# A change to a kernel

A Trainium2 kernel in raw Bass. Each change is traced through the code before it is run; then its result is given, and at the end why.

## The inputs

The reference program's inputs, by name, type and shape:

~~~text
x: float32 [4096, 128]
adj: float32 [4096, 4096]
L0_gnn_W: float32 [128, 256]
L0_gnn_b: float32 [128]
L1_gnn_W: float32 [128, 128]
L1_gnn_b: float32 [128]
L2_gnn_W_msg: float32 [128, 128]
L2_gnn_b_msg: float32 [128]
L2_gnn_W_ih: float32 [384, 128]
L2_gnn_W_hh: float32 [384, 128]
L2_gnn_b_ih: float32 [384]
L2_gnn_b_hh: float32 [384]
L3_gnn_W1: float32 [128, 128]
L3_gnn_b1: float32 [128]
L3_gnn_W2: float32 [128, 128]
L3_gnn_b2: float32 [128]
~~~

## The kernel

This version passes the check below. Parts that the changes do not touch are left out, as marked.

~~~python
import concourse.bass as bass
from concourse import mybir
from collections import namedtuple
from contextlib import ExitStack
P = 128
N = 4096
BLK = 512
TPB = BLK // P
NB = N // BLK
NT = N // P
UK = 2
HALVES = TPB // UK
UNITS = NB * HALVES
SLOTS = 10
STAGED = 6
BANKS = 4
TOPK = 4
GSLOTS = 8
(IDENT, W_SELF, W_NEIGH, W_L1, W_MSG, W_IR, W_IZ, W_IN, W_HR, W_HZ, W_HN, W_LAP1, W_LAP2,
 ROW_L1, ROW_LAP1, ROW_LAP2) = range(16)
(C_L0, C_MSG, C_IR, C_IZ, C_IN, C_HR, C_HZ, C_HN) = range(8)
PACK = 16 * P + 8
Visit = namedtuple("Visit", "n b u feeds split")
Pending = namedtuple("Pending", "us engine p b name")
SPLIT_US, WHOLE_US = 1.38, 1.73
LEAD = {"PE": 0, "ACT": 4, "DVE": 3}
CHAIN = {
    0: (("ACT", "move_out", 0.3), ("PE", "mix", 1.5), ("ACT", "mix_out", 3.0), ("PE", "natural", 4.5),
        ("DVE", "degrees", 6.0), ("ACT", "degree_roots", 6.0), ("DVE", "residual", 7.5), ("ACT", "roots", 8.5),
        ("DVE", "normalise", 8.5), ("PE", "h_transposes", 11.5), ("ACT", "rectify", 12.0), ("PE", "operand", 13.0),
        ("ACT", "operand_out", 13.5), ("DVE", "operand_rest", 20.0)),
    1: (("DVE", "add_out", 0.3), ("ACT", "move_out", 0.3), ("PE", "natural", 1.8), ("DVE", "l1_rows", 3.5),
        ("ACT", "squares", 6.0), ("DVE", "square_floor", 7.5), ("ACT", "norms", 8.0), ("DVE", "residual", 9.5),
        ("ACT", "roots", 12.5), ("DVE", "normalise", 12.5), ("PE", "h_transposes", 15.3), ("ACT", "rectify", 17.3),
        ("PE", "operand", 18.0), ("ACT", "operand_out", 19.3), ("DVE", "operand_rest", 19.8)),
    2: (("DVE", "add_out", 0.3), ("ACT", "move_out", 4.5), ("PE", "gates_rz", 5.8), ("ACT", "sigmoids", 9.5),
        ("PE", "gates_n", 10.0), ("DVE", "reset", 12.5), ("ACT", "candidate", 15.5), ("DVE", "update", 15.5),
        ("PE", "natural", 21.2), ("DVE", "residual", 23.8), ("ACT", "roots", 26.0), ("DVE", "normalise", 26.0),
        ("PE", "h_transposes", 28.8), ("ACT", "rectify", 28.8), ("PE", "operand", 31.0),
        ("ACT", "operand_out", 33.5), ("DVE", "operand_rest", 35.0)),
    3: (("DVE", "add_out", 0.3), ("ACT", "move_out", 0.3), ("PE", "natural", 1.8), ("DVE", "lap_rows", 3.0),
        ("PE", "z_transposes", 5.5), ("ACT", "z_out", 6.5), ("ACT", "squares", 7.0), ("DVE", "z_rest", 7.2),
        ("DVE", "square_parts", 9.0), ("PE", "square_row", 11.0), ("ACT", "aug_out", 12.0)),
}
STAGGER = {0: 11.0, 1: 16.0, 2: 14.0, 3: 9.0}
OWN_US = {0: 4.0, 1: 1.9, 2: 7.9, 3: 1.8}
FILL = 6
WHOLE_BESIDE_SCANS = tuple(range(UNITS))
WHOLE_LAST = (7, 15)
LAST_US, NEAR_US, NEAR_FIRST = 1.5, 6.1, 9.0
class Plan:
    def __init__(self):
        self.visits, self.due = [], {"PE": {}, "ACT": {}, "DVE": {}}
        self.rank, self.spans, self.at_hand = {}, {}, {}
        self.us, self.begun, self.pending = 0.0, 0.0, []
        left = {(p, b): set(range(NB)) for p in range(4) for b in range(NB)}
        for p in range(4):
            order = list(range(NB)) if p % 2 == 0 else list(range(NB))[::-1]
            newest, early, filled = order[0], 0, 0
            while p and filled < FILL:
                b = order[early]
                early, filled = early + 1, filled + len(left[p, b] - {newest})
                for kb in sorted(left[p, b] - {newest}):
                    self.visit(p, b, kb, left, False)
            for b in order[:early]:
                if newest in left[p, b]:
                    self.visit(p, b, newest, left, False)
                self.finish(p, b)
            for b in order[early:]:
                while left[p, b]:
                    self.visit(p, b, self.next_of(p, b, left), left, p < 3)
                if (p + 1, b, p) in self.spans:
                    self.pending.append(Pending(self.us + (3.3, 0.3, 12.0)[p], "ACT", p + 1, b, "part_out"))
                self.finish(p, b)
        self.rows_end = len(self.visits)
        self.place(0.0, flush=True)
        for n in range(UNITS * NB):
            b, j = n // UNITS, n % UNITS
            u = j if b else (NB - 1 - j // HALVES) * HALVES + j % HALVES
            self.visits.append(Visit(len(self.visits), b, u, (4,), j not in (WHOLE_BESIDE_SCANS, WHOLE_LAST)[b > 0]))
            self.spans.setdefault((4, b, 4), [len(self.visits) - 1, 0])[1] = len(self.visits) - 1
        opened = sorted(self.spans, key=lambda g: (self.spans[g][0], g[0]))
        self.bank = {g: i % BANKS for i, g in enumerate(opened)}
        self.bank_before = {g: opened[i - BANKS] for i, g in enumerate(opened) if i >= BANKS}
        self.near_due = {}
        for t in range(NT):
            at = min(UNITS + int((NEAR_FIRST + NEAR_US * t) / LAST_US), UNITS * NB)
            self.near_due.setdefault(self.rows_end + at, []).append(t)
        self.split_count, n = {}, 0
        for v in self.visits:
            self.split_count[v.n], n = n, n + v.split
        self.moved, self.added = {}, {}
        for at in sorted(self.due["ACT"]):
            for name, p, b in self.due["ACT"][at]:
                if name in ("move_out", "part_out"):
                    self.moved[name, p, b] = len(self.moved) + 1
        for at in sorted(self.due["DVE"]):
            for name, p, b in self.due["DVE"][at]:
                if name == "add_out":
                    self.added[p, b] = len(self.added) + 1
        for b in range(NB):
            self.moved["move_out", 4, b] = len(self.moved) + 1
    def next_of(self, p, b, left):
        now = len(self.visits)
        fresh = [kb for kb in left[p, b] if p == 3 or (p, kb) not in self.rank]
        ready = [kb for kb in left[p, b] if self.at_hand.get((p + 1, kb), now + 1) <= now]
        return min(fresh) if fresh else min(ready, key=lambda kb: self.rank[p, kb]) if ready else \
            min(left[p, b], key=lambda kb: self.rank[p, kb])
    def visit(self, p, b, kb, left, may_share):
        if p and (p, kb) not in self.at_hand:
            self.place(0.0, flush=True)
        share = may_share and kb in left[p + 1, b] and self.at_hand.get((p + 1, kb), 1 << 20) <= len(self.visits)
        feeds = (p, p + 1) if share else (p,)
        for half in range(HALVES):
            n = len(self.visits)
            self.visits.append(Visit(n, b, kb * HALVES + half, feeds, p > 0 or share))
            for q in feeds:
                self.spans.setdefault((q, b, p), [n, n])[1] = n
            self.us += len(feeds) * SPLIT_US if p > 0 or share else WHOLE_US
            self.place(self.us)
        for q in feeds:
            left[q, b].discard(kb)
    def place(self, until, flush=False):
        now, kept = len(self.visits) - 1, []
        for s in sorted(self.pending):
            if s.us <= until or flush:
                at = now if flush else now + LEAD[s.engine]
                at = max(at, max(self.due[s.engine], default=0))
                self.due[s.engine].setdefault(at, []).append((s.name, s.p, s.b))
                if s.name == "operand_rest":
                    self.at_hand[s.p + 1, s.b] = at + 1
            else:
                kept.append(s)
        self.pending = kept
    def finish(self, p, b):
        self.rank[p, b] = sum(1 for q, _ in self.rank if q == p)
        begin = max(self.us, self.begun + STAGGER[p]) if self.rank[p, b] else self.us
        self.begun = begin
        for engine, name, after in CHAIN[p]:
            if name in ("add_out", "move_out"):
                if p in (0, 2) and name == "move_out" or (name == "add_out") == ((p, b, p - 1) in self.spans):
                    self.pending.append(Pending(self.us + after, engine, p, b, name))
            else:
                self.pending.append(Pending(begin + after, engine, p, b, name))
        self.us += OWN_US[p]
PLAN = Plan()
class Steps:
    def __init__(self, eng, sem):
        self.eng, self.sem, self.n = eng, sem, 0
    def add(self, ins):
        ins.then_inc(self.sem, 1)
        self.n += 1
    def settle(self):
        self.eng.wait_ge(self.sem, self.n)
def gnn_stack(nc, x_in, at_in, pack_in, scaled_rows, out):
    fp32, bf16, u32, r32 = mybir.dt.float32, mybir.dt.bfloat16, mybir.dt.uint32, mybir.dt.float32r
    ALU, ACT = mybir.AluOpType, mybir.ActivationFunctionType
    ctx = ExitStack()
    with ctx:
        def sb(name, shape, dt=fp32):
            return ctx.enter_context(nc.sbuf_tensor(name, shape, dt))
        def sem(name):
            return ctx.enter_context(nc.semaphore(name))
        place = [(nc.sbuf_base + 31) // 32 * 32]
        def at(name, shape, dt, offset):
            return nc.alloc_sbuf_tensor_at(name, shape, dt, offset=offset)
        def take(name, kib):
            place[0] += kib * 1024
            ctx.enter_context(nc.sbuf_tensor(name, [P, kib * 256], fp32))
            return place[0] - kib * 1024
        even, odd_at, ring_at = take("area_even", 32), take("area_odd", 32), take("area_ring", 4 * SLOTS)
        a_at, b_at, hi_at = take("area_a", 16), take("area_b", 16), take("area_hi", 4 * STAGED)
        G_hi = [at("G_even_hi", [P, NB, TPB, P], r32, even), at("G_odd_hi", [P, NB, TPB, P], r32, odd_at)]
        G_lo = [at("G_even_lo", [P, NB, TPB, P], r32, even + 16384),
                at("G_odd_lo", [P, NB, TPB, P], r32, odd_at + 16384)]
        z_lo = at("z_lo", [P, NB, BLK], r32, even)
        scores = [at("scores0", [P, N], fp32, hi_at), at("scores1", [P, N], fp32, even + 16384)]
        near = at("near", [P, TPB, P], fp32, even)
        landing = at("landing", [P, GSLOTS, TOPK, P], fp32, even + 16384)
        ring = at("ring", [P, SLOTS, UK, BLK], fp32, ring_at)
        A_lo = at("A_lo", [P, SLOTS, UK, BLK], r32, ring_at)
        in_a = at("in_a", [P, NB, BLK], fp32, a_at)
        G_last = at("G_last", [P, NB, TPB, P], fp32, a_at)
        in_b = at("in_b", [P, NB, BLK], fp32, b_at)
        z_hi = at("z_hi", [P, NB, BLK], r32, b_at)
        G_first = at("G_first", [P, NB, TPB, P], fp32, b_at)
        X = sb("X", [P, NB, TPB, P])
        A_hi = at("A_hi", [P, STAGED, UK, BLK], r32, hi_at)
        pack = sb("pack", [P, PACK])
        colsum = sb("colsum", [P, TPB, BLK])
        gate_r, new, gate_z, cand = (colsum[:, i, :] for i in range(4))
        rows_T = sb("rows_T", [P, 2, BLK])
        nat = sb("nat", [P, TPB, P])
        folded = nat[:, :, :].rearrange("p t f -> p (t f)")
        hn = sb("hn", [P, TPB, P])
        hTs = sb("hTs", [P, BLK])
        stats = sb("stats", [P, 2, TPB, 6])
        meanvar = sb("meanvar", [P, 2, TPB, 2])
        std = sb("std", [P, 2, TPB])
        rstd = sb("rstd", [P, TPB])
        first_scale = sb("first_scale", [P, 2, TPB])
        first_bias = sb("first_bias", [P, 2, TPB])
        degree = sb("degree", [P, NB, TPB])
        deg_pair = sb("deg_pair", [P, 2, TPB])
        deg_root = sb("deg_root", [P, 2, TPB])
        inv_root = sb("inv_root", [P, NB, 2, TPB])
        ssum = sb("ssum", [P, TPB])
        norm = sb("norm", [P, TPB])
        neg_sq = sb("neg_sq", [P, NT])
        sq_aug = colsum[0:3, :, :].bitcast(bf16).rearrange("p t (b n) -> p (t b) n", n=BLK)
        sq_cols = sb("sq_cols", [P, TPB])
        sq_parts = sb("sq_parts", [P, TPB, 3], bf16)
        sq_rest = sb("sq_rest", [P, 2, TPB])
        ident16 = sb("ident16", [P, P], bf16)
        ones3 = sb("ones3", [3, P], bf16)
        ones = sb("ones", [P, 1])
        eps_ln = sb("eps_ln", [P, 1])
        eps_d2 = sb("eps_d2", [P, 1])
        gate_bias = sb("gate_bias", [P, 2])
        warm = sb("warm", [P, 1])
        best = rows_T[:, 0, 0:NT * 8].rearrange("p (t e) -> p t e", e=8)
        best_at = sb("best_at", [P, NT, 8], u32)
        simil = sb("simil", [P, NT, TOPK])
        deg2 = sb("deg2", [P, NT])
        root2 = sb("root2", [P, NT])
        d2inv = sb("d2inv", [P, NT])
        ps = ctx.enter_context(nc.psum_tensor("ps", [P, 8, BLK], fp32))
        TB, GB, AUX = 4, 5, 6
        w = lambda i: pack[:, i * P:(i + 1) * P]
        col = lambda i: pack[:, 16 * P + i:16 * P + i + 1]
        ident = w(IDENT)
        flat = lambda t, b: t[:, b, :, :].rearrange("p t f -> p (t f)")
        wide = lambda t: t[:, :, :].rearrange("p t f -> p (t f)")
        sums_of = lambda p, b: (in_a, in_b, in_b)[p - 1][:, b, :]
        pack_loaded, rest_loaded, consts_set = sem("pack_loaded"), sem("rest_loaded"), sem("consts_set")
        x_loaded = [sem(f"x_loaded{b}") for b in range(NB)]
        at_loaded = [sem(f"at_loaded{s}") for s in range(SLOTS)]
        used, summed = sem("used"), sem("summed")
        upper_ready, lower_ready = sem("upper_ready"), sem("lower_ready")
        moved, added = sem("moved"), sem("added")
        first_scaled, first_ready, firsthi_ready, firstlo_ready = (
            sem("first_scaled"), sem("first_ready"), sem("firsthi_ready"), sem("firstlo_ready"))
        mix_full, mixed = sem("mix_full"), sem("mixed")
        nat_full = sem("nat_full")
        stats_ready, std_ready, hn_ready = sem("stats_ready"), sem("std_ready"), sem("hn_ready")
        hT_full, hTs_ready, g_full, g_ready = sem("hT_full"), sem("hTs_ready"), sem("g_full"), sem("g_ready")
        ghi_ready = sem("ghi_ready")
        raw_full, raw_ready = sem("raw_full"), sem("raw_ready")
        colsum_ready, degree_full = sem("colsum_ready"), sem("degree_full")
        pair_ready, root_ready, inv_ready = sem("pair_ready"), sem("root_ready"), sem("inv_ready")
        v_ready, ss_ready, ssmax_ready, norm_ready = sem("v_ready"), sem("ss_ready"), sem("ssmax_ready"), sem("norm_ready")
        rz_full, rz_ready, n_full, t_ready, n_ready, u_ready = (
            sem("rz_full"), sem("rz_ready"), sem("n_full"), sem("t_ready"), sem("n_ready"), sem("u_ready"))
        z_ready, zT_full, zhi_ready, zlo_ready = sem("z_ready"), sem("zT_full"), sem("zhi_ready"), sem("zlo_ready")
        sqparts_ready, sqrow_full, aug_ready = sem("sqparts_ready"), sem("sqrow_full"), sem("aug_ready")
        half_full, half_out, scanned = sem("half_full"), sem("half_out"), sem("scanned")
        clamp_ready, dist_ready, simil_ready, deg2_ready, root2_ready = (
            sem("clamp_ready"), sem("dist_ready"), sem("simil_ready"), sem("deg2_ready"), sem("root2_ready"))
        last_ready, lasthi_ready, lastlo_ready = sem("last_ready"), sem("lasthi_ready"), sem("lastlo_ready")
        zss_ready, negsq_ready = sem("zss_ready"), sem("negsq_ready")
        d2_ready, scaled_ready = sem("d2_ready"), sem("scaled_ready")
        rows_stored = sem("rows_stored")
        gathered = [sem(f"gathered{s}") for s in range(GSLOTS)]
        weighted, x_final, out_stored = sem("weighted"), sem("x_final"), sem("out_stored")
        bias_ready, dve_step = sem("bias_ready"), sem("dve_step")
        rank = PLAN.rank
        nth = lambda p, b: NB * p + rank[p, b] + 1
        nth_h = lambda p, b: NB * (p + 1) + rank[p, b] + 1
        nth_hn = lambda p, b: NB * p + rank[p, b] + 1
        nth_in = lambda p, b: rank[p, b] + 1
        in_order = lambda p: sorted(range(NB), key=lambda b: rank[p, b])
        loaded_value = lambda n: 16 * (n // SLOTS + 1)
        row_end = lambda p, b: PLAN.spans[p, b, p][1] + 1
        slot_of = lambda v: PLAN.split_count[v.n] % STAGED
        seek_blocks = in_order(3)
        seek = [TPB * b + n for b in seek_blocks for n in range(TPB)]
        first_hT = (TB, GB)
        block = ctx.enter_context(nc.Block())
        @block.sync
        def _(sp):
            def load_x(b):
                sp.dma_start(X[:, b, :, :], x_in[:, b, :, :]).then_inc(x_loaded[b], 16)
            def load_unit(v):
                s = v.n % SLOTS
                if v.n >= SLOTS:
                    sp.wait_ge(used, v.n - SLOTS + 1)
                    if v.n - SLOTS < NB * UNITS:
                        sp.wait_ge(summed, v.n - SLOTS + 1)
                sp.dma_start(ring[:, s, :, :], at_in[v.b, v.u, :, :, :]).then_inc(at_loaded[s], 16)
            def send(b):
                sp.wait_ge(x_final, b + 1)
                sp.dma_start(out[b, :, :, :], X[:, b, :, :]).then_inc(out_stored, 16)
            sent = 0
            load_x(0)
            load_unit(PLAN.visits[0])
            sp.dma_start(pack[:, 0:3 * P], pack_in[:, 0:3 * P]).then_inc(pack_loaded, 16)
            load_x(1)
            for v in PLAN.visits[1:NB - 2]:
                load_unit(v)
                load_x(v.n + 1)
            load_x(NB - 1)
            for v in PLAN.visits[NB - 2:SLOTS]:
                load_unit(v)
            sp.dma_start(pack[:, 3 * P:PACK], pack_in[:, 3 * P:PACK]).then_inc(rest_loaded, 16)
            for v in PLAN.visits[SLOTS:]:
                load_unit(v)
                for t in PLAN.near_due.get(v.n - SLOTS - 2, ()):
                    if t % TPB == TPB - 1:
                        send(t // TPB)
                        sent += 1
            for b in range(sent, NB):
                send(b)
            sp.wait_ge(out_stored, 16 * NB)
        @block.tensor
        def _(pe):
            mm = nc.tensor.matmul
            def begin(q, b, p):
                g = (q, b, p)
                if g in PLAN.bank_before:
                    r, c, at_p = PLAN.bank_before[g]
                    if r > at_p:
                        pe.wait_ge(moved, PLAN.moved["part_out", r, c])
                    elif (r, c) in PLAN.added:
                        pe.wait_ge(added, PLAN.added[r, c])
                    else:
                        pe.wait_ge(moved, PLAN.moved["move_out", r, c])
            def operand_of(v, q, p):
                kb = v.u // HALVES
                if q == 0 and v.split:
                    pe.wait_ge(firstlo_ready, kb + 1)
                elif q == 0:
                    pe.wait_ge(first_ready, kb + 1)
                elif q < 4:
                    pe.wait_ge(g_ready, nth_h(q - 1, kb) - NB)
                elif v.b == 0:
                    pe.wait_ge(lastlo_ready if v.split else last_ready, NB - kb)
                else:
                    pe.wait_ge(lastlo_ready, NB)
            def visit(v):
                p, s, kb = v.feeds[0], v.n % SLOTS, v.u // HALVES
                for q in v.feeds:
                    if PLAN.spans[q, v.b, p][0] == v.n:
                        begin(q, v.b, p)
                    if v.u % HALVES == 0:
                        operand_of(v, q, p)
                if v.split:
                    pe.wait_ge(lower_ready, PLAN.split_count[v.n] + 1)
                else:
                    pe.wait_ge(at_loaded[s], loaded_value(v.n))
                for q in v.feeds:
                    acc, odd = ps[:, PLAN.bank[q, v.b, p], :], 1 if q == 4 else q % 2
                    first, last = PLAN.spans[q, v.b, p]
                    for k in range(UK):
                        t = v.u % HALVES * UK + k
                        start, stop = v.n == first and k == 0, v.n == last and k == UK - 1
                        if v.split:
                            hi, lo = A_hi[:, slot_of(v), k, :], A_lo[:, s, k, :]
                            mm(acc, G_hi[odd][:, kb, t, :], hi, start=start, stop=False)
                            mm(acc, G_hi[odd][:, kb, t, :], lo, start=False, stop=False)
                            done = mm(acc, G_lo[odd][:, kb, t, :], hi, start=False, stop=stop)
                        else:
                            G = G_first if q == 0 else G_last
                            done = mm(acc, G[:, kb, t, :], ring[:, s, k, :], start=start, stop=stop)
                done.then_inc(used, 1)
            def natural(p, b):
                if p == 0:
                    degree_sums(b)
                if p == 2:
                    pe.wait_ge(u_ready, nth_in(p, b))
                    if rank[p, b]:
                        pe.wait_ge(raw_ready, rank[p, b])
                    src = cand
                elif p in (0, 4):
                    if p == 0:
                        pe.wait_ge(mixed, nth_in(0, b))
                    else:
                        pe.wait_ge(moved, PLAN.moved["move_out", p, b])
                    src = rows_T[:, (b if p == 4 else rank[p, b]) % 2, :]
                else:
                    if (p, b) in PLAN.added:
                        pe.wait_ge(added, PLAN.added[p, b])
                    else:
                        pe.wait_ge(moved, PLAN.moved["move_out", p, b])
                    src = sums_of(p, b)
                bank = TB
                if p == 4:
                    bank = TB + b % BANKS
                    if b >= BANKS:
                        pe.wait_ge(x_final, b - BANKS + 1)
                elif p == 3 and rank[p, b]:
                    pe.wait_ge(zlo_ready, rank[p, b])
                elif p == 3:
                    pe.wait_ge(raw_ready, NB)
                else:
                    pe.wait_ge(hTs_ready, nth_h(p, b) - 1)
                for n in range(TPB):
                    last = nc.tensor.transpose(ps[:, bank, n * P:(n + 1) * P], src[:, n * P:(n + 1) * P], ident)
                last.then_inc(nat_full, 1)
            def mix(b):
                pe.wait_ge(moved, PLAN.moved["move_out", 0, b])
                if rank[0, b]:
                    pe.wait_ge(mixed, rank[0, b])
                mm(ps[:, AUX + 1, :], w(W_NEIGH), rows_T[:, rank[0, b] % 2, :], start=True, stop=False)
                pe.wait_ge(hTs_ready, b + 1)
                mm(ps[:, AUX + 1, :], w(W_SELF), in_a[:, b, :], start=False, stop=True).then_inc(mix_full, 1)
            def h_transposes(p, b):
                pe.wait_ge(hn_ready, nth_hn(p, b))
                for n in range(TPB):
                    last = nc.tensor.transpose(ps[:, TB, n * P:(n + 1) * P], hn[:, n, :], ident)
                last.then_inc(hT_full, 1)
            def first_transposes(b):
                pe.wait_ge(first_ready, b + 1)
                if b >= 2:
                    pe.wait_ge(hTs_ready, b - 1)
                for n in range(TPB):
                    last = nc.tensor.transpose(ps[:, first_hT[b % 2], n * P:(n + 1) * P], G_first[:, b, n, :], ident)
                last.then_inc(hT_full, 1)
            def operand(p, b):
                h = nth_h(p, b)
                pe.wait_ge(hTs_ready, h)
                if h > NB + 1:
                    pe.wait_ge(g_ready, h - NB - 1)
                for n in range(TPB):
                    last = mm(ps[:, GB, n * P:(n + 1) * P], hTs[:, n * P:(n + 1) * P],
                              w((W_L1, W_MSG, W_LAP1)[p]), start=True, stop=True)
                last.then_inc(g_full, 1)
                if p == 2:
                    for n in range(TPB):
                        last = mm(ps[:, TB, n * P:(n + 1) * P], hTs[:, n * P:(n + 1) * P], w(W_LAP2),
                                  start=True, stop=True)
                    last.then_inc(raw_full, 1)
            def degree_sums(b):
                pe.wait_ge(colsum_ready, nth_in(0, b))
                if rank[0, b]:
                    pe.wait_ge(pair_ready, rank[0, b])
                for n in range(TPB):
                    last = mm(ps[:, AUX, n:n + 1], folded[:, n * P:(n + 1) * P], ones[:, :],
                              start=True, stop=True)
                last.then_inc(degree_full, 1)
            def gates_rz(b):
                pe.wait_ge(moved, PLAN.moved["move_out", 2, b])
                if rank[2, b]:
                    pe.wait_ge(t_ready, rank[2, b])
                else:
                    pe.wait_ge(pair_ready, NB)
                for n, (wi, wh) in enumerate(((W_IR, W_HR), (W_IZ, W_HZ))):
                    mm(ps[:, AUX + n, :], w(wi), sums_of(2, b), start=True, stop=False)
                    last = mm(ps[:, AUX + n, :], w(wh), in_a[:, b, :], start=False, stop=True)
                last.then_inc(rz_full, 1)
            def gates_n(b):
                pe.wait_ge(rz_ready, nth_in(2, b))
                mm(ps[:, AUX, :], w(W_IN), sums_of(2, b), start=True, stop=True)
                mm(ps[:, AUX + 1, :], w(W_HN), in_a[:, b, :], start=True, stop=True).then_inc(n_full, 1)
            def z_transposes(b):
                pe.wait_ge(z_ready, nth_in(3, b))
                for n in range(TPB):
                    last = nc.tensor.transpose(ps[:, TB, n * P:(n + 1) * P], nat[:, n, :], ident)
                last.then_inc(zT_full, 1)
            def square_row(b):
                pe.wait_ge(sqparts_ready, nth_in(3, b))
                if rank[3, b]:
                    pe.wait_ge(aug_ready, rank[3, b])
                else:
                    pe.wait_ge(g_ready, 3 * NB)
                for n in range(TPB):
                    last = mm(ps[0:3, GB, n * P:(n + 1) * P], sq_parts[:, n, :], ident16[:, :], start=True, stop=True)
                last.then_inc(sqrow_full, 1)
            def step(name, p, b):
                if name == "natural":
                    natural(p, b)
                elif name == "mix":
                    mix(b)
                elif name == "h_transposes":
                    h_transposes(p, b)
                elif name == "operand":
                    operand(p, b)
                elif name == "gates_rz":
                    gates_rz(b)
                elif name == "gates_n":
                    gates_n(b)
                elif name == "z_transposes":
                    z_transposes(b)
                else:
                    square_row(b)
            pe.wait_ge(consts_set, 1)
            for v in PLAN.visits[:UNITS]:
                visit(v)
                if v.n == 0:
                    pe.wait_ge(pack_loaded, 16)
                if v.u % HALVES == HALVES - 1:
                    first_transposes(v.u // HALVES)
                if v.n == UNITS - 1:
                    pe.wait_ge(rest_loaded, 16)
                for name, p, b in PLAN.due["PE"].get(v.n, ()):
                    step(name, p, b)
            for v in PLAN.visits[UNITS:PLAN.rows_end]:
                visit(v)
                for name, p, b in PLAN.due["PE"].get(v.n, ()):
                    if v.n < PLAN.rows_end - 1 or (p, b) != (3, seek_blocks[-1]):
                        step(name, p, b)
            half_of = lambda c: (c // 4 + 1) % 2
            columns = (*range(4, 8), *range(4))
            bank_of = lambda c: c % 4 + 4 * half_of(c)
            def pair_columns(t, cs):
                at_row = t % TPB * P
                hi, lo = (z[:, t // TPB, at_row:at_row + P] for z in (z_hi, z_lo))
                for c in cs:
                    mm(ps[:, bank_of(c), :], ones3[:, :], sq_aug[:, c, :], start=True, stop=False)
                for c in cs:
                    mm(ps[:, bank_of(c), :], hi, z_hi[:, c, :], start=False, stop=False)
                    mm(ps[:, bank_of(c), :], hi, z_lo[:, c, :], start=False, stop=False)
                    last = mm(ps[:, bank_of(c), :], lo, z_hi[:, c, :], start=False, stop=True)
                last.then_inc(half_full, 1)
            def pair_rows(i):
                for half in range(2):
                    pe.wait_ge(half_out, 2 * i + half - 1)
                    pair_columns(seek[i], columns[4 * half:4 * half + 4])
            def first_pairs(cs):
                for c in cs:
                    pe.wait_ge(aug_ready, nth_in(3, c))
                    pe.wait_ge(zlo_ready, nth_in(3, c))
                pair_columns(seek[0], cs)
            last_row = seek_blocks[-1]
            natural(3, last_row)
            pe.wait_ge(added, len(PLAN.added))
            first_pairs(columns[0:4])
            z_transposes(last_row)
            square_row(last_row)
            first_pairs(columns[4:8])
            for i in range(1, NT):
                pair_rows(i)
            pe.wait_ge(half_out, 2 * NT)
            for v in PLAN.visits[PLAN.rows_end:]:
                visit(v)
                if v.b and v.u == 2 + (v.b == 1):
                    natural(4, v.b - 1)
            natural(4, NB - 1)
        @block.scalar
        def _(act):
            def f(out_ap, in_ap, func, **k):
                return nc.scalar.activation(out_ap, in_ap, func, **k)
            def move_out(p, b):
                if p == 2 and (p, b) in PLAN.added:
                    act.wait_ge(added, PLAN.added[p, b])
                    f(sums_of(p, b), sums_of(p, b), ACT.Relu, bias=col(C_MSG)).then_inc(moved, 1)
                    return
                act.wait_ge(used, row_end(p, b))
                acc = ps[:, PLAN.bank[p, b, p], :]
                if p in (0, 4):
                    c = b if p == 4 else rank[p, b]
                    if c >= 2:
                        act.wait_ge(nat_full, NB * p + c - 1)
                if p in (0, 4):
                    ins = f(rows_T[:, c % 2, :], acc, ACT.Copy)
                elif p == 2:
                    ins = f(sums_of(p, b), acc, ACT.Relu, bias=col(C_MSG))
                else:
                    if p == 3:
                        act.wait_ge(n_full, nth_in(2, b))
                    ins = f(sums_of(p, b), acc, ACT.Copy)
                ins.then_inc(moved, 1)
            def mix_out(b):
                act.wait_ge(mix_full, nth_in(0, b))
                f(rows_T[:, rank[0, b] % 2, :], ps[:, AUX + 1, :], ACT.Relu, bias=col(C_L0)).then_inc(mixed, 1)
            def part_out(p, b):
                act.wait_ge(used, PLAN.spans[p, b, p - 1][1] + 1)
                if p == 1:
                    act.wait_ge(mix_full, nth_in(0, b))
                if p == 3:
                    act.wait_ge(n_full, nth_in(2, b))
                f(sums_of(p, b), ps[:, PLAN.bank[p, b, p - 1], :], ACT.Copy).then_inc(moved, 1)
            def roots(h, odd=0):
                act.wait_ge(stats_ready, h + 1)
                f(std[:, odd, :], meanvar[:, odd, :, 1], ACT.Sqrt, bias=eps_ln[:, :]).then_inc(std_ready, 1)
            def rectify(p, b):
                act.wait_ge(hT_full, nth_h(p, b))
                if p == 1:
                    f(in_a[:, b, :], ps[:, TB, :], ACT.Relu)
                if nth_hn(p, b) > 1:
                    act.wait_ge(g_full, nth_hn(p, b) - 1)
                if p == 2 and rank[p, b]:
                    act.wait_ge(raw_full, rank[p, b])
                f(hTs[:, :], ps[:, TB, :], ACT.Relu).then_inc(hTs_ready, 1)
            def operand_out(p, b):
                act.wait_ge(g_full, nth_hn(p, b))
                if p == 1:
# ... lines 587 to 593 left out
                if p == 2:
                    act.wait_ge(raw_full, nth_in(2, b))
                    f(flat(G_last, b), ps[:, TB, :], ACT.Copy).then_inc(raw_ready, 1)
            def degree_roots(b):
                act.wait_ge(pair_ready, nth_in(0, b))
                f(deg_root[:, :, :], deg_pair[:, :, :], ACT.Sqrt).then_inc(root_ready, 1)
# ... lines 600 to 614 left out
            def norms(b):
                act.wait_ge(ssmax_ready, nth_in(1, b))
                f(norm[:, :], ssum[:, :], ACT.Sqrt).then_inc(norm_ready, 1)
            def sigmoids(b):
                act.wait_ge(rz_full, nth_in(2, b))
                if rank[2, b]:
                    act.wait_ge(u_ready, rank[2, b])
                else:
                    act.wait_ge(bias_ready, 1)
                f(gate_r, ps[:, AUX, :], ACT.Sigmoid, bias=gate_bias[:, 0:1])
                f(gate_z, ps[:, AUX + 1, :], ACT.Sigmoid, bias=gate_bias[:, 1:2]).then_inc(rz_ready, 1)
            def candidate(b):
                act.wait_ge(t_ready, nth_in(2, b))
                f(new, cand, ACT.Tanh, bias=col(C_IN)).then_inc(n_ready, 1)
            def z_out(b):
                act.wait_ge(zT_full, nth_in(3, b))
                f(z_hi[:, b, :], ps[:, TB, :], ACT.Copy).then_inc(zhi_ready, 1)
            def aug_out(b):
                act.wait_ge(sqrow_full, nth_in(3, b))
                f(sq_aug[:, b, :], ps[0:3, GB, :], ACT.Copy).then_inc(aug_ready, 1)
            def scale_neighbours(t):
                slot = landing[:, t % GSLOTS, :, :]
                act.wait_ge(gathered[t % GSLOTS], 16 * TOPK * (t // GSLOTS + 1))
                for r in range(TOPK):
                    last = f(slot[:, r, :], slot[:, r, :], ACT.Copy, scale=simil[:, t, r:r + 1])
                last.then_inc(scaled_ready, 1)
            def upper(v):
                s = v.n % SLOTS
                act.wait_ge(at_loaded[s], loaded_value(v.n))
                if v in STAGED_BEFORE:
                    act.wait_ge(used, STAGED_BEFORE[v].n + 1)
                f(A_hi[:, slot_of(v), :, :], ring[:, s, :, :], ACT.Copy).then_inc(upper_ready, 1)
            def step(name, p, b):
                if name == "move_out":
                    move_out(p, b)
                elif name == "part_out":
                    part_out(p, b)
                elif name == "mix_out":
                    mix_out(b)
                elif name == "roots":
                    roots(nth_h(p, b) - 1)
                elif name == "rectify":
                    rectify(p, b)
                elif name == "operand_out":
                    operand_out(p, b)
                elif name == "degree_roots":
                    degree_roots(b)
                elif name == "squares":
                    squares(p, b)
# ... lines 664 to 673 left out
            def first_rows(b):
                act.wait_ge(first_scaled, b + 1)
                for n in range(TPB):
                    last = f(G_first[:, b, n, :], X[:, b, n, :], ACT.Relu, scale=first_scale[:, b % 2, n:n + 1],
                             bias=first_bias[:, b % 2, n:n + 1])
                last.then_inc(first_ready, 1)
            def first_turned(b):
                act.wait_ge(hT_full, b + 1)
                f(in_a[:, b, :], ps[:, first_hT[b % 2], :], ACT.Copy).then_inc(hTs_ready, 1)
            def first_upper(b):
                f(flat(G_hi[0], b), flat(G_first, b), ACT.Copy).then_inc(firsthi_ready, 1)
            act.wait_ge(consts_set, 1)
            f(warm[:, :], ones[:, :], ACT.Sqrt)
            roots(0)
            for b in range(NB):
                first_rows(b)
                if b + 1 < NB:
                    roots(b + 1, (b + 1) % 2)
                if b:
                    first_turned(b - 1)
            first_turned(NB - 1)
            act.wait_ge(rest_loaded, 16)
            last_row = seek_blocks[-1]
            for v in PLAN.visits[:PLAN.rows_end]:
# ... lines 698 to 706 left out
            def pair_out(i):
                t = seek[i]
                if i >= 2:
                    act.wait_ge(scanned, i - 1)
                for half in range(2):
                    act.wait_ge(half_full, 2 * i + half + 1)
                    at_col = N // 2 * (1 - half)
                    f(scores[i % 2][:, at_col:at_col + N // 2],
                      ps[:, 4 * half:4 * half + 4, :].rearrange("p c n -> p (c n)"), ACT.Identity,
                      scale=2.0, bias=neg_sq[:, t:t + 1]).then_inc(half_out, 1)
            def similarity(m):
                rows = simil[:, TPB * seek_blocks[m]:TPB * (seek_blocks[m] + 1), :]
                act.wait_ge(clamp_ready, m + 1)
                f(rows, rows, ACT.Sqrt, scale=-1.0, bias=eps_d2[:, :]).then_inc(dist_ready, 1)
                act.wait_ge(dist_ready, m + 1)
                f(rows, rows, ACT.Exp, scale=-0.5).then_inc(simil_ready, 1)
            def new_roots(m):
                rows = slice(TPB * seek_blocks[m], TPB * (seek_blocks[m] + 1))
                act.wait_ge(deg2_ready, m + 1)
                f(root2[:, rows], deg2[:, rows], ACT.Sqrt).then_inc(root2_ready, 1)
            def scale_last(m):
                b = seek_blocks[m]
                act.wait_ge(d2_ready, m + 1)
                for n in range(TPB):
                    last = f(G_last[:, b, n, :], G_last[:, b, n, :], ACT.Copy,
                             scale=d2inv[:, TPB * b + n:TPB * b + n + 1])
                last.then_inc(last_ready, 1)
                act.wait_ge(last_ready, m + 1)
                f(flat(G_hi[1], b), flat(G_last, b), ACT.Copy).then_inc(lasthi_ready, 1)
# ... lines 736 to 759 left out
            for j, v in enumerate(PLAN.visits[PLAN.rows_end:]):
                if v.split:
                    upper(v)
                if v.b and j % UNITS == 3:
                    move_out(4, v.b - 1)
                for t in PLAN.near_due.get(v.n, ()):
                    scale_neighbours(t)
            move_out(4, NB - 1)
            for t in PLAN.near_due.get(PLAN.rows_end + UNITS * NB, ()):
                scale_neighbours(t)
        @block.vector
        def _(dve):
            v_ = nc.vector
            own = Steps(dve, dve_step)
            def statistics(h, b, odd=0):
                for n in range(TPB):
                    last = v_.bn_stats(stats[:, odd, n, :], X[:, b, n, :])
                own.add(last)
                own.settle()
                for n in range(TPB):
                    last = v_.bn_aggr(meanvar[:, odd, n, :], stats[:, odd, n, :])
                last.then_inc(stats_ready, 1)
            def normalise(h, b):
                dve.wait_ge(std_ready, h + 1)
                own.add(v_.reciprocal(rstd[:, :], std[:, 0, :]))
                own.settle()
                if h > NB:
                    dve.wait_ge(hT_full, h)
                for n in range(TPB):
                    last = v_.tensor_scalar(hn[:, n, :], X[:, b, n, :], meanvar[:, 0, n, 0:1],
                                            rstd[:, n:n + 1], ALU.subtract, ALU.mult)
                last.then_inc(hn_ready, 1)
            def operand_rest(p, b):
                odd = (p + 1) % 2
                dve.wait_ge(ghi_ready, nth_in(p, b) + NB * p)
# ... lines 795 to 804 left out
            def add_unit(v):
                s, j = v.n % SLOTS, v.n % UNITS
                dve.wait_ge(at_loaded[s], loaded_value(v.n))
                half = colsum[:, j % 2 * UK:j % 2 * UK + UK, :]
                if j < 2:
                    if v.b and j == 0:
                        dve.wait_ge(colsum_ready, v.b)
                    ins = v_.tensor_copy(half, ring[:, s, :, :])
                else:
                    dve.wait_ge(summed, v.n - 1)
                    ins = v_.tensor_tensor(half, half, ring[:, s, :, :], ALU.add)
                ins.then_inc(summed, 1)
            def fold(b):
                dve.wait_ge(summed, UNITS * (b + 1))
                own.add(v_.tensor_tensor(colsum[:, 0:2, :], colsum[:, 0:2, :], colsum[:, 2:4, :], ALU.add))
                own.settle()
                if b:
                    dve.wait_ge(degree_full, b)
                v_.tensor_tensor(folded, colsum[:, 0, :], colsum[:, 1, :], ALU.add).then_inc(colsum_ready, 1)
            def degrees(b):
                dve.wait_ge(degree_full, nth_in(0, b))
                if rank[0, b]:
                    dve.wait_ge(root_ready, rank[0, b])
                v_.tensor_copy(degree[:, b, :], ps[:, AUX, 0:TPB])
                v_.tensor_copy(deg_pair[:, 0, :], ps[:, AUX, 0:TPB])
                v_.tensor_scalar(deg_pair[:, 1, :], ps[:, AUX, 0:TPB], 1.0, None, ALU.add).then_inc(pair_ready, 1)
            def add_out(p, b):
                dve.wait_ge(used, row_end(p, b))
                dve.wait_ge(moved, PLAN.moved["part_out", p, b])
                v_.tensor_tensor(sums_of(p, b), sums_of(p, b), ps[:, PLAN.bank[p, b, p], :],
                                 ALU.add).then_inc(added, 1)
            def residual(p, b):
                if p == 0:
                    dve.wait_ge(root_ready, nth_in(0, b))
# ... lines 839 to 852 left out
            def l1_rows(b):
                dve.wait_ge(nat_full, nth(1, b))
                own.add(v_.tensor_tensor(wide(nat), flat(G_lo[1], b).bitcast(fp32), ps[:, TB, :], ALU.add))
                own.settle()
                own.add(v_.tensor_tensor(wide(nat), wide(nat), flat(G_hi[1], b).bitcast(fp32), ALU.add))
                own.settle()
                for n in range(TPB):
                    last = v_.scalar_tensor_tensor(nat[:, n, :], nat[:, n, :], inv_root[:, b, 1, n:n + 1],
                                                   w(ROW_L1), ALU.mult, ALU.add)
                last.then_inc(v_ready, 1)
            def square_floor(b):
                dve.wait_ge(ss_ready, nth_in(1, b))
                v_.tensor_scalar(ssum[:, :], ssum[:, :], 1e-24, None, ALU.max).then_inc(ssmax_ready, 1)
            def reset(b):
                dve.wait_ge(n_full, nth_in(2, b))
                own.add(v_.scalar_tensor_tensor(cand, ps[:, AUX + 1, :], col(C_HN), gate_r, ALU.add, ALU.mult))
                own.settle()
                v_.tensor_tensor(cand, cand, ps[:, AUX, :], ALU.add).then_inc(t_ready, 1)
            def update(b):
                dve.wait_ge(n_ready, nth_in(2, b))
                own.add(v_.tensor_tensor(cand, in_a[:, b, :], new, ALU.subtract))
                own.settle()
                own.add(v_.tensor_tensor(cand, cand, gate_z, ALU.mult))
                own.settle()
                v_.tensor_tensor(cand, cand, new, ALU.add).then_inc(u_ready, 1)
            def lap_rows(b):
                dve.wait_ge(nat_full, nth(3, b))
                if rank[3, b]:
                    dve.wait_ge(zss_ready, rank[3, b])
                    dve.wait_ge(zT_full, rank[3, b])
                for n in range(TPB):
                    last = v_.scalar_tensor_tensor(nat[:, n, :], ps[:, TB, n * P:(n + 1) * P],
                                                   inv_root[:, b, 0, n:n + 1], w(ROW_LAP1), ALU.mult, ALU.add)
                own.add(last)
                own.settle()
                v_.scalar_tensor_tensor(wide(nat), wide(nat), 0.1, wide(nat), ALU.mult, ALU.max).then_inc(z_ready, 1)
            def z_rest(b):
                dve.wait_ge(zhi_ready, nth_in(3, b))
                v_.tensor_tensor(z_lo[:, b, :], ps[:, TB, :], z_hi[:, b, :].bitcast(fp32),
                                 ALU.subtract).then_inc(zlo_ready, 1)
# ... lines 893 to 908 left out
            def lower(v):
                s, count = v.n % SLOTS, PLAN.split_count[v.n]
                dve.wait_ge(upper_ready, count + 1)
                v_.tensor_tensor(A_lo[:, s, :, :], ring[:, s, :, :], A_hi[:, slot_of(v), :, :].bitcast(fp32),
                                 ALU.subtract).then_inc(lower_ready, 1)
            def step(name, p, b):
                if name == "add_out":
                    add_out(p, b)
                elif name == "degrees":
                    degrees(b)
                elif name == "residual":
                    residual(p, b)
                elif name == "normalise":
                    normalise(nth_h(p, b) - 1, b)
                elif name == "operand_rest":
                    operand_rest(p, b)
                elif name == "l1_rows":
                    l1_rows(b)
# ... lines 927 to 938 left out
            def first_statistics(b):
                dve.wait_ge(x_loaded[b], 16)
                statistics(b, b, b % 2)
            def first_rows(b):
                dve.wait_ge(std_ready, b + 1)
                if b >= 2:
                    dve.wait_ge(first_ready, b - 1)
                scale = first_scale[:, b % 2, :]
                own.add(v_.reciprocal(scale, std[:, b % 2, :]))
                own.settle()
                v_.scalar_tensor_tensor(first_bias[:, b % 2, :], meanvar[:, b % 2, :, 0], -1.0, scale,
                                        ALU.mult, ALU.mult).then_inc(first_scaled, 1)
# ... lines 951 to 960 left out
            def first_lower(b):
                dve.wait_ge(firsthi_ready, b + 1)
                v_.tensor_tensor(flat(G_lo[0], b), flat(G_first, b), flat(G_hi[0], b).bitcast(fp32),
                                 ALU.subtract).then_inc(firstlo_ready, 1)
            dve.wait_ge(rest_loaded, 16)
            v_.tensor_copy(ident16[:, :], ident)
            v_.tensor_tensor(gate_bias[:, :], pack[:, 16 * P + C_IR:16 * P + C_IR + 2],
                             pack[:, 16 * P + C_HR:16 * P + C_HR + 2], ALU.add).then_inc(bias_ready, 1)
            for v in PLAN.visits[:UNITS]:
                for name, p, b in PLAN.due["DVE"].get(v.n, ()):
                    step(name, p, b)
            for v in PLAN.visits[UNITS:PLAN.rows_end]:
# ... lines 973 to 978 left out
                if v.feeds[0] == 0 and v.n % UNITS == UNITS - 1:
                    fold(v.b)
                for name, p, b in PLAN.due["DVE"].get(v.n, ()):
                    step(name, p, b)
            for n in sorted(n for n in PLAN.due["DVE"] if n >= PLAN.rows_end):
                for name, p, b in PLAN.due["DVE"][n]:
                    step(name, p, b)
            def scan(i):
                t = seek[i]
                dve.wait_ge(half_out, 2 * i + 2)
                row = scores[i % 2][:, :]
                own.add(v_.max(best[:, t, :], row))
                own.settle()
                v_.max_index(best_at[:, t, :], best[:, t, :], row).then_inc(scanned, 1)
            def clamp(m):
                b = seek_blocks[m]
                own.settle()
                v_.tensor_scalar(simil[:, TPB * b:TPB * (b + 1), :], best[:, TPB * b:TPB * (b + 1), 0:TOPK],
                                 0.0, None, ALU.min).then_inc(clamp_ready, 1)
            def new_degrees(m):
                b = seek_blocks[m]
                rows = slice(TPB * b, TPB * (b + 1))
                dve.wait_ge(simil_ready, m + 1)
                own.add(v_.reduce_sum(deg2[:, rows], simil[:, rows, :], axis=mybir.AxisListType.X))
                own.settle()
                v_.tensor_tensor(deg2[:, rows], deg2[:, rows], degree[:, b, :], ALU.add).then_inc(deg2_ready, 1)
            def new_inverse(m):
                rows = slice(TPB * seek_blocks[m], TPB * (seek_blocks[m] + 1))
                dve.wait_ge(root2_ready, m + 1)
                v_.reciprocal(d2inv[:, rows], root2[:, rows]).then_inc(d2_ready, 1)
            def last_rest(m):
                b = seek_blocks[m]
                dve.wait_ge(lasthi_ready, m + 1)
                v_.tensor_tensor(flat(G_lo[1], b), flat(G_last, b), flat(G_hi[1], b).bitcast(fp32),
                                 ALU.subtract).then_inc(lastlo_ready, 1)
            def weigh(t):
                k = t % TPB
                dve.wait_ge(scaled_ready, t + 1)
                slot = landing[:, t % GSLOTS, :, :]
                own.add(v_.tensor_tensor(slot[:, 0:2, :], slot[:, 0:2, :], slot[:, 2:4, :], ALU.add))
                own.settle()
                v_.tensor_tensor(near[:, k, :], slot[:, 0, :], slot[:, 1, :], ALU.add).then_inc(weighted, 1)
            def last_rows(b):
                dve.wait_ge(weighted, TPB * b + TPB)
                dve.wait_ge(nat_full, 4 * NB + b + 1)
                own.add(v_.tensor_tensor(wide(nat), wide(near), ps[:, TB + b % BANKS, :], ALU.add))
                own.settle()
                for n in range(TPB):
                    t = TPB * b + n
                    last = v_.scalar_tensor_tensor(nat[:, n, :], nat[:, n, :], d2inv[:, t:t + 1], w(ROW_LAP2),
                                                   ALU.mult, ALU.add)
                own.add(last)
                own.settle()
                v_.tensor_tensor(flat(X, b), flat(X, b), wide(nat), ALU.add).then_inc(x_final, 1)
# ... lines 1033 to 1083 left out
_STAGED = [v for v in PLAN.visits if v.split]
STAGED_BEFORE = {v: _STAGED[i - STAGED] for i, v in enumerate(_STAGED) if i >= STAGED}
def kernel(**inputs):
# ... lines 1087 to 1100 left out
    cols = [get("L0_gnn_b"), get("L2_gnn_b_msg"), bi[0], bi[1], bi[2], bh[0], bh[1], bh[2]]
    pack = np.ascontiguousarray(np.concatenate(mats + [c.reshape(P, 1) for c in cols], axis=1))
    nc = bacc.Bacc("TRN2", target_bir_lowering=False, num_devices=1, dynamic_dma_scratch_size=8192)
    arrays = {"x_rows": x, "adj_t": at, "packed": pack}
    aps = [nc.dram_tensor(n, a.shape, fp32, kind="ExternalInput").ap() for n, a in arrays.items()]
    scaled_rows = nc.dram_tensor("scaled_rows", (N, P), fp32, kind="Internal").ap()
    out = nc.dram_tensor("out_rows", (NB, P, TPB, P), fp32, kind="ExternalOutput").ap()
# ... lines 1108 to 1112 left out
~~~

## The check

Each version is built for the chip and then run in the instruction-level simulator with its race detector on. The run must end, and the outputs must be finite and agree with the reference within bounds. A version can fail by a data race, a semaphore race, a deadlock, NaN or inf, wrong values, a read of memory that it has not written, or a refusal by the build. The simulator fills memory that was never written with NaN and refuses most reads of bytes that still belong to an earlier tile.

## Change 1, to the kernel above

~~~diff
--- before.py
+++ after.py
@@ -25,10 +25,10 @@
 SPLIT_US, WHOLE_US = 1.38, 1.73
 LEAD = {"PE": 0, "ACT": 4, "DVE": 3}
 CHAIN = {
-    0: (("ACT", "move_out", 0.3), ("PE", "mix", 1.5), ("ACT", "mix_out", 3.0), ("PE", "natural", 4.5),
-        ("DVE", "degrees", 6.0), ("ACT", "degree_roots", 6.0), ("DVE", "residual", 7.5), ("ACT", "roots", 8.5),
-        ("DVE", "normalise", 8.5), ("PE", "h_transposes", 11.5), ("ACT", "rectify", 12.0), ("PE", "operand", 13.0),
-        ("ACT", "operand_out", 13.5), ("DVE", "operand_rest", 20.0)),
+    0: (("ACT", "move_out", 0.3), ("PE", "mix", 2.0), ("ACT", "mix_out", 3.5), ("DVE", "degrees", 5.5),
+        ("ACT", "degree_roots", 5.5), ("PE", "natural", 6.5), ("DVE", "residual", 9.5), ("ACT", "roots", 10.5),
+        ("DVE", "normalise", 10.5), ("PE", "h_transposes", 13.5), ("ACT", "rectify", 14.0), ("PE", "operand", 15.0),
+        ("ACT", "operand_out", 15.5), ("DVE", "operand_rest", 20.0)),
     1: (("DVE", "add_out", 0.3), ("ACT", "move_out", 0.3), ("PE", "natural", 1.8), ("DVE", "l1_rows", 3.5),
         ("ACT", "squares", 6.0), ("DVE", "square_floor", 7.5), ("ACT", "norms", 8.0), ("DVE", "residual", 9.5),
         ("ACT", "roots", 12.5), ("DVE", "normalise", 12.5), ("PE", "h_transposes", 15.3), ("ACT", "rectify", 17.3),
@@ -70,7 +70,7 @@
                 while left[p, b]:
                     self.visit(p, b, self.next_of(p, b, left), left, p < 3)
                 if (p + 1, b, p) in self.spans:
-                    self.pending.append(Pending(self.us + (3.3, 0.3, 12.0)[p], "ACT", p + 1, b, "part_out"))
+                    self.pending.append(Pending(self.us + (3.8, 0.3, 12.0)[p], "ACT", p + 1, b, "part_out"))
                 self.finish(p, b)
         self.rows_end = len(self.visits)
         self.place(0.0, flush=True)
@@ -299,9 +299,9 @@
                 load_unit(v)
                 load_x(v.n + 1)
             load_x(NB - 1)
+            sp.dma_start(pack[:, 3 * P:PACK], pack_in[:, 3 * P:PACK]).then_inc(rest_loaded, 16)
             for v in PLAN.visits[NB - 2:SLOTS]:
                 load_unit(v)
-            sp.dma_start(pack[:, 3 * P:PACK], pack_in[:, 3 * P:PACK]).then_inc(rest_loaded, 16)
             for v in PLAN.visits[SLOTS:]:
                 load_unit(v)
                 for t in PLAN.near_due.get(v.n - SLOTS - 2, ()):
@@ -363,8 +363,6 @@
                             done = mm(acc, G[:, kb, t, :], ring[:, s, k, :], start=start, stop=stop)
                 done.then_inc(used, 1)
             def natural(p, b):
-                if p == 0:
-                    degree_sums(b)
                 if p == 2:
                     pe.wait_ge(u_ready, nth_in(p, b))
                     if rank[p, b]:
@@ -397,6 +395,7 @@
                     last = nc.tensor.transpose(ps[:, bank, n * P:(n + 1) * P], src[:, n * P:(n + 1) * P], ident)
                 last.then_inc(nat_full, 1)
             def mix(b):
+                degree_sums(b)
                 pe.wait_ge(moved, PLAN.moved["move_out", 0, b])
                 if rank[0, b]:
                     pe.wait_ge(mixed, rank[0, b])
~~~

### Trace

1. The diff, hunk by hunk.
 - `CHAIN[0]`: mix 2.0, mix_out 3.5, degrees and degree_roots 5.5, natural 6.5; the steps from residual to operand_out come about 2 us later, and operand_rest stays at 20.0. This alters places in `PLAN.due` on PE, ACT and DVE.
 - part_out for p = 0: 3.3 becomes 3.8, which affects the target values of `moved`.
 - SP: the DMA of `pack[:, 3*P:PACK]` (`rest_loaded`) now comes before units 6 to 9.
 - `natural` loses `degree_sums(b)`: PSUM bank AUX = 6, `folded` (= nat), `colsum_ready`, `pair_ready`, `degree_full`.
 - `mix` gains `degree_sums(b)` as its first line.

2. Where do the steps fall? Block b of p = 0 has 16 visits; U is `us` after the last, and n0 = 16(b+1) is the next visit. `finish` adds `OWN_US[0]` = 4.0. Sixteen visits exceed the stagger of 11, so begin = U. The next block's first kb is its own index (the smallest unfinished one), which has no operand at hand. It is therefore unshared and costs 1.73, giving U + 5.73 after n0. Steps up to 5.5 are placed there: PE at n0, ACT at n0+4, DVE at n0+3. natural (6.5) goes to n0+1, reached at 7.46 when that visit is unshared.

3. Does the visit order change? `next_of` and sharing use `at_hand`, which comes from operand_rest, still 20.0. `place` keeps the time order and each engine's maximum. No count of visits or bank assignment depends on the altered offsets.

4. Can PE stall for ever in `mix` on `pe.wait_ge(colsum_ready, nth_in(0, b))`? For b = 1, n0 = 32 and the value is 2. The second increment is `fold(1)`, which DVE issues at visit 31, ahead of every step at 35. The latter comes from mix(0) at PE visit 16, which needs only `colsum_ready` 1. For b = 7 the values are 8 and `degree_full` 7, the same pattern. The call of fold(0) for visit 15 is not printed; PE already needed its increment in natural(0), and the increment does not depend on the mix. No cycle here.

5. Does mix's added dependence close a cycle through ACT? ACT reaches n0+4 and runs move_out, mix_out, part_out and degree_roots in that time order.
 - move_out waits `used` >= n0, given by earlier visits, and for c >= 2 `nat_full` c-1, given by natural(c-2).
 - mix_out waits `mix_full`, hence fold(b) at DVE n0-1, which needs no ACT step of block b.
 - degree_roots waits `pair_ready` b+1 from degrees at DVE n0+3. That needs `degree_full` b+1, which PE gives before it waits on `moved`.
 - ACT getting to n0+4 needs at most the staged unit six back, n0-2, and slot reuse at used >= n0-5.
 PE has passed those before n0. The cycle stays open.

6. Is bank AUX overwritten too soon? `degree_sums` waits `pair_ready >= rank`. For b = 1 that is 1, and the increment rides on the last of the three DVE reads of `ps[:, AUX, 0:TPB]`. DVE is a strict FIFO, so a count of 1 covers the two copies before it. The Trainium skill (PSUM) warns that a same bank × quadrant access by two engines is a hardware error; here PE and DVE are separated by `pair_ready` one way and `degree_full` the other. `mix` writes AUX+1 = 7, a different bank, guarded by `mixed`. gates_rz first uses AUX after `pair_ready` NB. Ordered both ways.

7. Is `folded` intact when read? It aliases nat. fold(b) writes it; fold(b+1) waits `degree_full` b+1. residual(b) of DVE, partly left out, follows degrees(b), which waits `degree_full` b+1. residual(b-1) lies some ten visits before fold(b) in DVE order. The first l1_rows follows the last degrees. So the earlier read only widens the gap. Operands are unchanged: nat and `ones` in SBUF, output in PSUM.

8. degrees no longer follows natural. Does it need natural's result? It reads only AUX and writes `degree` and `deg_pair` after `root_ready >= rank`, which protects `deg_pair` from degree_roots(b-1). residual waits `root_ready`; its remaining lines are left out, but its place after natural and roots' dependence on it are kept.

9. part_out writes in_a[:, b], which mix reads through W_SELF. It waits `mix_full` nth_in(0,b), and that increment sits on that very matmul. At 3.8 it still follows mix_out at 3.5, so ACT does not hold mix_out behind part_out. Targets in `PLAN.moved` are counted from the rebuilt due lists, the same ones ACT walks, so each PE wait names the right count. `begin` for (0,b+1,0), once sharing is on, asks for (0,b-1)'s move_out, a block earlier. Met.

10. Later steps, unshared times: natural at PE n0+1; residual (9.5) at n0+3, so DVE n0+6; roots at ACT n0+7; normalise at DVE n0+6. normalise waits for ACT at n0+7: upper(n0+7) needs at most the staged unit n0+1, which PE completes before running natural there. Its load needs used and summed n0-2. The natural itself needs mixed from ACT n0+4. Then h_transposes (13.5) at PE n0+5, rectify at ACT n0+9, operand at PE n0+6, operand_out at ACT n0+10, whose load needs used n0+1. Every wait points to work reachable.

11. Block 7 may be drained by `flush` when p = 1 first needs its operand. All steps go to one visit index or the current maximum, sorted by time, so each engine keeps chain order: mix before natural on PE, degrees before residual on DVE. (1,4,1) reuses the bank of (1,7,0), whose part_out at 3.8 is still below OWN_US 4.0 and so is placed at the first p = 1 visit. No inversion.

12. rows_T: mix reads it after `moved`, mix_out rewrites it after `mix_full`, natural reads after `mixed`, and move_out of rank + 2 waits `nat_full`. Delaying natural is covered by that last count.

13. The SP DMA writes pack columns from 3P up, disjoint from the first load. Its semaphore has one increment of 16, and the readers (PE after visit 15, ACT, DVE) wait for 16. Units 6 to 9 carry no wait, so nothing blocks ahead of it. Moving it affects time only.

14. Weighing: the riskiest new access is the earlier `degree_sums` write to AUX and its read of `folded`; `pe.wait_ge(pair_ready, rank[0, b])` and `pe.wait_ge(colsum_ready, nth_in(0, b))` travel with the block and close both. The next risk, a cycle through mix_out, stays open because fold precedes it on DVE without needing ACT's block-b steps. Unprinted residual lines leave a small remainder. The forecast is a pass.

Verdict before the run: it passes the check (chance of passing: 91 in 100).

### Result

The version passed the check. It also gave the right result on a Trainium2 chip.

## Why change 1 passed

A near version deadlocked:

~~~text
DeadlockException: Deadlock detected!
simulate(): machine quiescent with 53 timeline(s) still parked — deadlock:
  core 0 I-10097: parked on SemWait { wait: SyncWait { sync_type: semaphore, id: 147, ant_name: Some("root_ready"), wait_mode: sem_ge_imm, wait_value: Some(1), wait_reg: None }, receive_overhead_ns: 7 }
  core 0 I-12778: parked on SemWait { wait: SyncWait { sync_type: semaphore, id: 174, ant_name: Some("last_ready"), wait_mode: sem_ge_imm, wait_value: Some(1), wait_reg: None }, receive_overhead_ns: 8 }
[cut]
~~~

From that version to this one:

~~~diff
--- before.py
+++ after.py
@@ -26,8 +26,8 @@
 LEAD = {"PE": 0, "ACT": 4, "DVE": 3}
 CHAIN = {
-    0: (("ACT", "move_out", 0.3), ("PE", "mix", 1.5), ("ACT", "mix_out", 3.0), ("PE", "natural", 4.5),
-        ("DVE", "degrees", 8.0), ("ACT", "degree_roots", 8.0), ("DVE", "residual", 7.5), ("ACT", "roots", 8.5),
-        ("DVE", "normalise", 8.5), ("PE", "h_transposes", 11.5), ("ACT", "rectify", 12.0), ("PE", "operand", 13.0),
-        ("ACT", "operand_out", 13.5), ("DVE", "operand_rest", 20.0)),
+    0: (("ACT", "move_out", 0.3), ("PE", "mix", 2.0), ("ACT", "mix_out", 3.5), ("DVE", "degrees", 5.5),
+        ("ACT", "degree_roots", 5.5), ("PE", "natural", 6.5), ("DVE", "residual", 9.5), ("ACT", "roots", 10.5),
+        ("DVE", "normalise", 10.5), ("PE", "h_transposes", 13.5), ("ACT", "rectify", 14.0), ("PE", "operand", 15.0),
+        ("ACT", "operand_out", 15.5), ("DVE", "operand_rest", 20.0)),
     1: (("DVE", "add_out", 0.3), ("ACT", "move_out", 0.3), ("PE", "natural", 1.8), ("DVE", "l1_rows", 3.5),
         ("ACT", "squares", 6.0), ("DVE", "square_floor", 7.5), ("ACT", "norms", 8.0), ("DVE", "residual", 9.5),
@@ -71,5 +71,5 @@
                     self.visit(p, b, self.next_of(p, b, left), left, p < 3)
                 if (p + 1, b, p) in self.spans:
-                    self.pending.append(Pending(self.us + (3.3, 0.3, 12.0)[p], "ACT", p + 1, b, "part_out"))
+                    self.pending.append(Pending(self.us + (3.8, 0.3, 12.0)[p], "ACT", p + 1, b, "part_out"))
                 self.finish(p, b)
         self.rows_end = len(self.visits)
~~~

The easiest place to break is the DVE order of two block-b steps. `residual` begins for p = 0 with `dve.wait_ge(root_ready, nth_in(0, b))`. That increment comes from ACT `degree_roots`, which waits on `pair_ready`, and only DVE `degrees` increments `pair_ready`. So `degrees` must be issued before `residual`. `place` walks `sorted(self.pending)` and keeps time order within each engine, so the offsets in `CHAIN[0]` fix the order. The code decides this, since DVE waits in the order in which it issues.

Here the entries are `("DVE", "degrees", 5.5)` and `("DVE", "residual", 9.5)`. For block 0 they fall at DVE visits 19 and 22, with `degree_roots` at ACT visit 20 between them.

The near version had `("DVE", "degrees", 8.0)` beside `("DVE", "residual", 7.5)`. With U the time after block 0's last visit, block 1's first three visits end at U + 5.73, U + 7.46 and U + 9.19, so both are placed after the third one, in one list, with `residual` first. DVE then waits for `root_ready` 1, which its own later `degrees` must lead to. The message shows exactly that wait: I-10097 parked on `root_ready` with `wait_value: Some(1)`. The `last_ready` wait of I-12778 is likely downstream.

Moving `degree_sums` into `mix`, which both versions do, puts the sums on PE ahead of `natural`, in time for the early `degrees`.

The trace in hindsight. The forecast was right. Steps 2, 8 and 10 decided it: `degrees` at n0+3 on DVE, `degree_roots` at n0+4 on ACT, `residual` at n0+6 on DVE; step 11 names the order outright. Step 14 ranked the bank AUX access as riskiest, while the near run broke on the `root_ready` order.

Step 11 is false in "(1,4,1) reuses the bank of (1,7,0)". The spans open as (0,7,0), (1,7,0), (1,6,1), (1,5,1), (1,4,1), (1,7,1), so with `BANKS` = 4 it reuses the bank of (0,7,0), and (1,7,1) takes that of (1,7,0). The ordering still holds. Step 1 is also wrong that the new `part_out` offset affects the target values of `moved`: at 3.3 and at 3.8 alike it is placed at the same ACT visit as its block's `move_out` and after it, so those counts do not change.

Steps 4, 7 and 8 touched left-out lines for fold(0) and `residual`; the pass settles them for the simulator, and the chip run gave the right result.

To carry over. When step times in a schedule table are changed, sort each engine's steps by the new times and check that a step that waits on another engine's answer still follows its own engine's step that starts that answer, as `residual` must follow `degrees` here.
